# A change to a kernel

A Trainium2 kernel in raw Bass. Each change is traced through the code before it is run; then its result is given, and at the end why.

## The inputs

From the reference program:

~~~python
kernel_name = 'mk_gps_d2_gnn_r8_ed2c9f'
~~~

The reference program's inputs, by name, type and shape:

~~~text
x: float32 [1250, 512]
src: int32 [40000]
dst: int32 [40000]
L0_gnn_gamma: float32 [3, 512]
L0_gnn_beta: float32 [3, 512]
L0_gnn_W: float32 [3, 512, 512]
L0_gnn_b: float32 [3, 512]
L0_mix_Wqkv: float32 [512, 1536]
L0_mix_Wout: float32 [512, 512]
L0_mix_bout: float32 [512]
L0_ffn_gate_w: float32 [16, 512]
L0_ffn_re_w1: float32 [16, 512, 256]
L0_ffn_re_b1: float32 [16, 256]
L0_ffn_re_w2: float32 [16, 256, 512]
L0_ffn_re_b2: float32 [16, 512]
L0_ffn_se_w1: float32 [2, 512, 256]
L0_ffn_se_b1: float32 [2, 256]
L0_ffn_se_w2: float32 [2, 256, 512]
L0_ffn_se_b2: float32 [2, 512]
L1_gnn_W1: float32 [512, 1024]
L1_gnn_a_src1: float32 [4, 256]
L1_gnn_a_dst1: float32 [4, 256]
L1_gnn_b1: float32 [1024]
L1_gnn_W2: float32 [1024, 1024]
L1_gnn_a_src2: float32 [4, 256]
L1_gnn_a_dst2: float32 [4, 256]
L1_gnn_b2: float32 [1024]
L1_gnn_Wfc: float32 [1024, 512]
L1_gnn_bfc: float32 [512]
L1_mix_Wqkv: float32 [1536, 512]
L1_mix_temperature: float32 [8, 1, 1]
L1_mix_Wproj: float32 [512, 512]
L1_mix_bproj: float32 [512]
L1_ffn_gate_w: float32 [512, 16]
L1_ffn_gate_b: float32 [16]
L1_ffn_shared_w1: float32 [512, 768]
L1_ffn_shared_b1: float32 [768]
L1_ffn_shared_w2: float32 [384, 512]
L1_ffn_shared_b2: float32 [512]
L1_ffn_shared_act: float32 [5]
L1_ffn_expert_w1: float32 [16, 512, 768]
L1_ffn_expert_b1: float32 [16, 768]
L1_ffn_expert_w2: float32 [16, 384, 512]
L1_ffn_expert_b2: float32 [16, 512]
L1_ffn_expert_act: float32 [16, 5]
~~~

## The kernel

This version passes the check below. Parts that the changes do not touch are left out, as marked.

~~~python
from contextlib import ExitStack
import concourse.bass as bass
import numpy as np
from concourse import mybir
from concourse.alu_op_type import AluOpType as ALU
ACT = mybir.ActivationFunctionType
AX_X = mybir.AxisListType.X
F32 = mybir.dt.float32
F16 = mybir.dt.float16
BF16 = mybir.dt.bfloat16
I32 = mybir.dt.int32
U16 = mybir.dt.uint16
P = 128
NODES = 1250
TS = 125
NT = NODES // TS
D = 512
KT = D // P
CHUNKS = [(0, 500), (500, 500), (1000, 250)]
# ... lines 20 to 23 left out
GROUP = 4
# ... lines 25 to 32 stand in the diff
    return (top * NODES + NE * (slots - 1)) // slots
HEADS = 4
HC = 256
class Arena:
    def __init__(self, whole, start, end):
        self.whole, self.at, self.end = whole, start, end
    def take(self, words, parts=P):
        a = self.at
        self.at += words
        assert self.at <= self.end, (self.at, self.end)
        return self.whole[0:parts, a:a + words]
# ... lines 44 to 48 left out
    def sem(name):
        taken.append(nc.alloc_semaphore(name=f"{name}_{stage}"))
        return taken[-1]
# ... lines 52 to 59 left out
def bcast_mid(ap, n):
    return ap.unsqueeze(1).to_broadcast([ap.shape[0], n, ap.shape[1]])
def bcast_last(ap, n):
    return ap.unsqueeze(2).to_broadcast([ap.shape[0], ap.shape[1], n])
def stage_setup(nc, st, x):
    with ExitStack() as ctx:
        sem = stage_semaphores(nc, ctx)
        x_loaded, zeroed = sem("x_loaded"), sem("zeroed")
        block = ctx.enter_context(nc.Block())
        @block.sync
        def _(sp):
            sp.dma_start(st.res3, x.rearrange("(t p) d -> p t d", p=TS)).then_inc(x_loaded, 16)
            sp.wait_ge(x_loaded, 16)
# ... lines 73 to 88 stand in the diff
        def _(dve):
# ... lines 90 to 96 left out
def stage_layernorm(nc, st, ar, kept=None):
    stats = ar.take(NT * 6, TS).rearrange("p (t s) -> p t s", s=6)
    moments = ar.take(NT * 2, TS).rearrange("p (t s) -> p t s", s=2)
    std, rstd, shift = (ar.take(NT, TS) for _ in range(3))
    NB = 3 if kept is None else NT
    normed = ar.take(3 * D, TS).rearrange("p (b d) -> p b d", b=3) if kept is None else kept
    with ExitStack() as ctx:
        sem = stage_semaphores(nc, ctx)
# ... lines 105 to 109 left out
        def _(dve):
# ... lines 111 to 116 left out
            dve.reciprocal(rstd, std).then_inc(rstd_ready, 1)
# ... lines 118 to 121 left out
            dve.wait_ge(rstd_ready, 2)
# ... lines 123 to 129 stand in the diff
            for t in range(NT):
# ... lines 131 to 145 left out
def stage_mix(nc, st, ar, wqkv, wout, bout, temperature=None):
# ... lines 147 to 166 left out
        sem = stage_semaphores(nc, ctx)
        w_loaded, wo_loaded, b_loaded, t_loaded, raw_loaded = (
            sem("w_loaded"), sem("wo_loaded"), sem("b_loaded"), sem("t_loaded"),
            [sem(f"raw_loaded{b}") for b in range(RAWS)])
# ... lines 171 to 392 left out
    rows = ar.take(2 * NODES, TS).rearrange("p (b n) -> p b n", b=2)
# ... lines 394 to 397 left out
        sem = stage_semaphores(nc, ctx)
        edges_loaded, nodes_ready, ends_ready = sem("edges_loaded"), sem("nodes_ready"), sem("ends_ready")
        edges_turned, least_ready, step, bound_ready = (
            sem("edges_turned"), sem("least_ready"), sem("step"), sem("bound_ready"))
        iota_ready, zeros_ready, hot_ready, hot_free = (
            sem("iota_ready"), sem("zeros_ready"), sem("hot_ready"), sem("hot_free"))
        rows_summed, rows_copied, rows_turned, counts_placed = (
            sem("rows_summed"), sem("rows_copied"), sem("rows_turned"), sem("counts_placed"))
# ... lines 406 to 570 left out
def stage_graph(nc, st, ar, gamma, beta, weights, bias):
# ... lines 572 to 586 left out
    X = st.turned
    fc = [(f, c) for f in range(KT) for c in range(3)]
    with ExitStack() as ctx:
        sem = stage_semaphores(nc, ctx)
        w_loaded, w_used, par_loaded = sem("w_loaded"), sem("w_used"), sem("par_loaded")
        step, deg_ready, root_ready, diag_ready, row_spread, row_ready = (
            sem("step"), sem("deg_ready"), sem("root_ready"), sem("diag_ready"), sem("row_spread"), sem("row_ready"))
# ... lines 594 to 597 left out
        final_turned, added, par_turned, own_set, own_free = (
            sem("final_turned"), sem("added"), sem("par_turned"), sem("own_set"), sem("own_free"))
# ... lines 600 to 743 left out
    top, shared, shared_weight, swiglu = 4, 2, 0.5, False
    slots, early = P, 3
    ff, blocks, w1_cols = 256, 2, 256
    gate_w, gate_b = "L0_ffn_gate_w", None
    w1, b1, w2, b2 = "L0_ffn_re_w1", "L0_ffn_re_b1", "L0_ffn_re_w2", "L0_ffn_re_b2"
    sw1, sb1, sw2, sb2 = "L0_ffn_se_w1", "L0_ffn_se_b1", "L0_ffn_se_w2", "L0_ffn_se_b2"
class L1_EXPERTS:
    top, shared, shared_weight, swiglu = 2, 1, 1.0, True
    slots, early = P, 1
    ff, blocks, w1_cols = 384, 3, 768
    gate_w, gate_b = "L1_ffn_gate_w", "L1_ffn_gate_b"
    w1, b1, w2, b2 = "L1_ffn_expert_w1", "L1_ffn_expert_b1", "L1_ffn_expert_w2", "L1_ffn_expert_b2"
    sw1, sb1, sw2, sb2 = "L1_ffn_shared_w1", "L1_ffn_shared_b1", "L1_ffn_shared_w2", "L1_ffn_shared_b2"
# ... lines 757 to 760 left out
    w1, w2, b1 = rt.slot_parts(rt.ring[:, RING_EXPERTS - 1 - e % RING_EXPERTS, :])
# ... lines 762 to 766 left out
def stage_experts(nc, st, ar, kind, ins, kept, out=None):
    total = NE + kind.shared
    rt = State()
    rt.most_pairs = most_pairs(kind)
    W, F = kind.w1_cols, kind.blocks
    SLOT = KT * W + F * D + W
    rt.ring = ar.whole[:, ar.end - RING_EXPERTS * SLOT:ar.end].rearrange("p (r n) -> p r n", r=RING_EXPERTS)
    rt.slot_parts = lambda slot: (slot[:, 0:KT * W].rearrange("p (k n) -> p k n", k=KT),
                                  slot[:, KT * W:KT * W + F * D].rearrange("p (f n) -> p f n", f=F),
# ... lines 776 to 798 stand in the diff
    combine, bias1, act5, clamps = rt.combine, rt.bias1, rt.act5, rt.clamps
    w1, w2 = rt.shared_w1, rt.shared_w2
    comb = combine.rearrange("p (t e) -> p t e", t=NT)
    gw_rows = ar.take(D, NE)
    gw = ar.take(KT * NE).rearrange("p (k e) -> p k e", k=KT)
# ... lines 804 to 814 stand in the diff
    SLOTS, MAX_PAIRS = kind.slots, rt.most_pairs
    LEVELS = -(-NODES // SLOTS)
    levels = ar.take(LEVELS, TS)
    over = ar.take(NE * LEVELS, TS).rearrange("p (e m) -> p e m", e=NE)
    steps, ends_a, ends_b, base = (ar.take(NE, TS) for _ in range(4))
    step_no, ended = ar.take(2 * MAX_PAIRS, TS), ar.take(2 * MAX_PAIRS * NE, TS)
# ... lines 821 to 824 left out
    slot_f = ar.take(kind.top * NT, TS).rearrange("p (k t) -> p k t", k=kind.top)
# ... lines 826 to 833 stand in the diff
    NU = len(units)
    if SW:
# ... lines 836 to 839 left out
        b1g = bias1.rearrange("p (m x) -> p m x", m=2)
    else:
# ... lines 842 to 847 stand in the diff
        gw_loaded, gb_loaded, b_loaded, act_loaded, gw_turned, gw_placed = (
            sem("gw_loaded"), sem("gb_loaded"), sem("b_loaded"), sem("act_loaded"), sem("gw_turned"), sem("gw_placed"))
        logits_made, logits_placed, logits_ready = sem("logits_made"), sem("logits_placed"), sem("logits_ready")
# ... lines 851 to 860 stand in the diff
        block = ctx.enter_context(nc.Block())
        @block.sync
        def _(sp):
            if kind.gate_b:
                sp.dma_start(gw, ins[kind.gate_w].rearrange("(k p) e -> p k e", p=P)).then_inc(gw_loaded, 16)
                sp.dma_start(gb, ins[kind.gate_b].unsqueeze(0).to_broadcast([TS, NE])).then_inc(gb_loaded, 16)
                sp.dma_start(act5[:, 0:NE * 5].rearrange("p (o x) -> p o x", o=1),
                             ins[kind.act].rearrange("e a -> (e a)").unsqueeze(0).unsqueeze(0)
                             .to_broadcast([P, 1, NE * 5])).then_inc(act_loaded, 16)
                sp.dma_start(act5[:, NE * 5:],
# ... lines 871 to 879 stand in the diff
                sp.dma_start(w1[n], s1[n].rearrange("(k p) n -> p k n", p=P)).then_inc(w1_loaded[n], 16)
            for n in range(kind.shared):
                sp.dma_start(w2[n], s2[n].rearrange("(k p) n -> p k n", p=P)).then_inc(w2_loaded, 16)
# ... lines 883 to 890 stand in the diff
        @block.gpsimd
        def _(pool):
            pool.memset(comb[:, :, NE:total], kind.shared_weight).then_inc(shared_set, 1)
# ... lines 894 to 910 stand in the diff
# ... lines 911 to 921 left out
            for t in range(NT):
                pe.wait_ge(logits_placed, t // 4 + 1)
# ... lines 924 to 930 stand in the diff
                    last = pe.transpose(st.bank[4][:, m * NB:(m + 1) * NB], halves[:, m, :], st.ident[0:NB, 0:NB])
# ... lines 932 to 950 left out
            pe.wait_ge(comb_ready, 1)
            pe.wait_ge(shared_set, 1)
            pe.wait_ge(up_taken, TAKES * NU)
            for t in range(NT):
                c, at = t // 4, (t % 4) * TS
                last = pe.transpose(st.bank[1 + c][0:total, at:at + TS], comb[:, t, :], st.ident[0:TS, 0:TS])
            last.then_inc(comb_turned, 1)
            pe.wait_ge(w2_loaded, 16 * (kind.shared + 2))
# ... lines 959 to 965 stand in the diff
                bank = st.bank[DOWN[t % len(DOWN)]]
                for n in range(kind.shared):
# ... lines 968 to 973 left out
        def _(act):
# ... lines 975 to 993 left out
            for m, (n, c, f) in enumerate(units):
                c0, cn = CHUNKS[c]
                act.wait_ge(up_ready, m + 1)
                if SW:
                    if m == 0:
# ... lines 999 to 1005 stand in the diff
                                   bias=b1g[:, 1, col:col + 1]).then_inc(up_taken, 1)
# ... lines 1007 to 1013 stand in the diff
                    act.nop().then_inc(up_taken, 1)
                    if m == COUNT_AFTER:
                        act.wait_ge(soft, 5)
                        act.activation(logits, logits, ACT.Exp).then_inc(exp_ready, 1)
# ... lines 1018 to 1024 left out
        def find_places(dve):
            done = [0]
            def link(ins):
                done[0] += 1
# ... lines 1029 to 1035 stand in the diff
            for t in range(NT):
                link(dve.tensor_tensor(run[:, t + 1, :], run[:, t, :], per_tile[:, t, :], ALU.add))
# ... lines 1038 to 1045 left out
            link(dve.tensor_scalar(base, base, float(SLOTS), None, ALU.mult))
            link(dve.tensor_tensor(place_f, within, run[:, 0:NT, :], ALU.add))
# ... lines 1048 to 1059 stand in the diff
            link(dve.tensor_copy(rt.expert_of, expert_f))
# ... lines 1061 to 1079 left out
        def _(dve):
# ... lines 1081 to 1103 left out
            dve.tensor_reduce(top1, logits, AX_X, ALU.max).then_inc(step, 1)
            dve.wait_ge(step, 1)
            dve.tensor_tensor(probs, logits, bcast_last(top1, NE), ALU.subtract).then_inc(step, 1)
            dve.wait_ge(exp_ready, 1)
            dve.tensor_reduce(total_p, probs, AX_X, ALU.add).then_inc(step, 1)
            dve.wait_ge(step, 3)
            dve.reciprocal(total_p, total_p).then_inc(step, 1)
# ... lines 1111 to 1145 stand in the diff
            if SW:
                dve.wait_ge(clamp_step, 5)
# ... lines 1148 to 1156 left out
                def mix(m):
# ... lines 1158 to 1165 left out
                    dve.scalar_tensor_tensor(out=hid[n][:, f, c0:c0 + cn], in0=U, scalar=own[:, 2:3], in1=S,
                                             op0=ALU.add, op1=ALU.mult).then_inc(hid_ready, 1)
                for m in range(NU):
                    clip(m)
# ... lines 1170 to 1176 stand in the diff
                                         op0=ALU.mult, op1=ALU.add).then_inc(down_added, 1)
def stage_attention(nc, st, ar, ins):
    slots_w = ar.take(5 * NT * ONCOL, TS)
    st.slots = slots_w.rearrange("p (s t d) -> p s t d", s=5, t=NT)
    region = ar.take(2 * NT * (NODES // 2))
    rows = ar.take(4 * NODES)
    st.turned = rows.rearrange("p (k n) -> p k n", k=KT)
    spare = ar.take(2 * NODES)
    st.brow = ar.take(HEADS * HC, TS)
    diag = ar.take(8 * TS, TS).rearrange("p (b n) -> p b n", b=2)
    small = [ar.take(NT * HEADS, TS).rearrange("p (t h) -> p t h", t=NT) for _ in range(6)]
    st.top_own, st.top_all, st.top_col, st.top_diag = (
        ar.take(HEADS, TS), ar.take(HEADS, TS), ar.take(1, HEADS), ar.take(HEADS, HEADS))
# ... lines 1190 to 1196 left out
    at = 8 * HEADS * HC
# ... lines 1198 to 1211 left out
        sem = stage_semaphores(nc, ctx)
# ... lines 1213 to 1230 left out
            def turn(t):
                if t >= 2:
                    pe.wait_ge(tile_placed, 2 * (t - 1))
                for k in range(8):
                    last = turn_tile(pe, st, t, k, st.bank[4 + 2 * (t % 2) + k // 4], (k % 4) * TS)
                    if k % 4 == 3:
                        last.then_inc(tile_turned, 1)
# ... lines 1238 to 1300 left out
        sem = stage_semaphores(nc, ctx)
# ... lines 1302 to 1440 left out
        sem = stage_semaphores(nc, ctx)
        w_loaded, b_loaded, res_biased = sem("w_loaded"), sem("b_loaded"), sem("res_biased")
# ... lines 1443 to 1455 left out
            def turn(t):
                if t >= 2:
                    pe.wait_ge(tile_placed, 2 * (t - 1))
                for k in range(8):
                    last = turn_tile(pe, st, t, k, st.bank[4 + 2 * (t % 2) + k // 4], (k % 4) * TS)
                    if k % 4 == 3:
                        last.then_inc(tile_turned, 1)
# ... lines 1463 to 1491 left out
def stage_routed(nc, st, ar, kind, ins, rt, out):
    F, W, SW = kind.blocks, kind.w1_cols, kind.swiglu
    R = RING_EXPERTS
# ... lines 1495 to 1512 stand in the diff
        clamps = rt.clamps.rearrange("p (m x) -> p m x", m=2)
        gate, up, sig = ([ar.take(F * P) for _ in range(2)] for _ in range(3))
    UP = [[0, 1], [2, 3]] if SW else [[0], [2]]
# ... lines 1516 to 1530 stand in the diff
            return eng.value_load(rt.pairs[0:1, 0:1], min_val=1, max_val=rt.most_pairs - 1)
# ... lines 1532 to 1535 left out
        sums = rt.sums
        @block.sync
        def _(sp):
# ... lines 1539 to 1544 left out
            sp.wait_ge(all_added, 1)
            if out is None:
                sp.dma_start(st.res3, sums[1:NODES + 1, :].rearrange("(t p) d -> p t d", p=TS)).then_inc(sums_read, 16)
            else:
                sp.dma_start(out, sums[1:NODES + 1, :]).then_inc(sums_read, 16)
# ... lines 1550 to 1582 stand in the diff
                for b in (1, 0):
                    tile(i, i * 2 + (2 - b), b)
# ... lines 1585 to 1590 stand in the diff
            def turn(g, b, loads):
                pe.wait_ge(rows_loaded[b], loads)
                pe.wait_ge(xt_placed, g + 1)
                for k in range(KT):
                    last = pe.transpose(st.bank[XT][:, k * P:(k + 1) * P], rows[b][:, k * P:(k + 1) * P], st.ident)
                last.then_inc(rows_turned, 1)
# ... lines 1597 to 1627 left out
            more = more_pairs(pe)
# ... lines 1629 to 1639 left out
            turn_hidden(g, 1)
# ... lines 1641 to 1648 stand in the diff
            def squash(g, b):
# ... lines 1650 to 1652 left out
                else:
# ... lines 1654 to 1671 stand in the diff
                for b in (1, 0):
                    g = i * 2 + (2 - b)
# ... lines 1674 to 1703 stand in the diff
                    dve.wait_ge(up_ready, g * PARTS + (h + 1))
# ... lines 1705 to 1707 left out
                own.then_inc(up_biased, 1)
            def swiglu(g, b):
# ... lines 1710 to 1722 left out
                dve.scalar_tensor_tensor(out=hid[b], in0=up[b], scalar=own_act[b][:, 2:3], in1=sig[b],
# ... lines 1724 to 1730 stand in the diff
            if SW:
                swiglu(0, 0)
            more = more_pairs(dve)
            with dve.Fori(0, more) as i:
                for b in (1, 0):
                    g = i * 2 + (2 - b)
                    bias(g, b)
                    place(g + 1, 1 - b)
                    if SW:
                        swiglu(g, b)
            g = more * 2 + 1
# ... lines 1742 to 1748 stand in the diff
        whole = ctx.enter_context(nc.sbuf_tensor("arena", [P, words], F32))
        st = State()
        st.bank = [ctx.enter_context(nc.psum_tensor(f"bank{i}", [P, 512], F32)) for i in range(8)]
        st.bank = [b[:, :] for b in st.bank]
        held = Arena(whole, 0, DYN)
        st.res3 = held.take(NT * D, TS).rearrange("p (t d) -> p t d", d=D)
# ... lines 1755 to 1771 stand in the diff
        st.counts_words = ar.take(NT * NODES, TS)
        st.counts = st.counts_words.rearrange("p (t n) -> p t n", t=NT)
        st.turned = ar.take(KT * NODES).rearrange("p (k n) -> p k n", k=KT)
# ... lines 1775 to 1779 left out
        st.in_deg, st.out_deg = own.take(NT, TS), own.take(NT, TS)
        stage_adjacency(nc, st, Arena(whole, own.at, words), ins["src"], ins["dst"])
        stage_graph(nc, st, Arena(whole, own.at, words), ins["L0_gnn_gamma"], ins["L0_gnn_beta"],
# ... lines 1783 to 1789 stand in the diff
        own.take(5 * NT * ONCOL + 2 * NT * (NODES // 2))
        st.turned = own.take(KT * NODES).rearrange("p (k n) -> p k n", k=KT)
        free = SplitArena(whole, [(DYN, own.at - KT * NODES), (own.at, words)])
        stage_layernorm(nc, st, Arena(whole, own.at, words))
        stage_mix(nc, st, free, ins["L1_mix_Wqkv"], ins["L1_mix_Wproj"],
                  ins["L1_mix_bproj"], ins["L1_mix_temperature"])
# ... lines 1796 to 1802 stand in the diff
    def __init__(self, whole, ranges):
        self.parts = [Arena(whole, a, b) for a, b in ranges]
    def take(self, words, parts=P):
        for a in self.parts:
            if a.at + words <= a.end:
                return a.take(words, parts)
        raise AssertionError("no room")
# ... lines 1810 to 1822 left out
~~~

## The check

Each version is built for the chip and then run in the instruction-level simulator with its race detector on. The run must end, and the outputs must be finite and agree with the reference within bounds. A version can fail by a data race, a semaphore race, a deadlock, NaN or inf, wrong values, a read of memory that it has not written, or a refusal by the build. The simulator fills memory that was never written with NaN and refuses most reads of bytes that still belong to an earlier tile. The race detector takes semaphore waits and drains, with what follows from them, as order. Queue order serves between TensorE's matmuls and transposes, except in the row-tile case below; on another engine it does not order a compute instruction's write after an earlier compute instruction's read, whatever the distance. It also counts as data races, when nothing orders them, two engines on one PSUM bank and 32-partition quadrant, reads included; two matmuls from different row tiles of one tiling mode into one bank and quadrant; and two Pool instructions in which different Q7 cores both read or both write the same 16 partitions, the cores being counted from each operand's start partition. A wait on an engine's compute instruction covers its earlier compute instructions. Most reads of SBUF or PSUM bytes last written under another tensor's name are refused, padding included.

## Change 1, to the kernel above

~~~diff
--- before.py
+++ after.py
@@ -25,8 +25,9 @@
 EPS = 1e-5
 ONCOL = 257
 NE = 16
-ROW = 532
+ROW = D + NE
 RING_EXPERTS = 3
+AHEAD = 4
 def most_pairs(kind):
     return (routed_steps(kind.top, kind.slots) + 1) // 2
 def routed_steps(top, slots):
@@ -73,16 +74,12 @@
         @block.gpsimd
         def _(pool):
             pool.memset(st.ident, 0.0).then_inc(zeroed, 1)
-            pool.memset(st.tri, 0.0).then_inc(zeroed, 1)
             pool.memset(st.before, 0.0).then_inc(zeroed, 1)
-            pool.wait_ge(zeroed, 3)
+            pool.wait_ge(zeroed, 2)
             pool.affine_select(out=st.before, in_=st.before, compare_op=ALU.is_ge, fill=1.0,
                                base=0, pattern=[[-1, TS]], channel_multiplier=1)
             pool.affine_select(out=st.ident, in_=st.ident, compare_op=ALU.not_equal, fill=1.0,
                                base=0, pattern=[[-1, P]], channel_multiplier=1)
-            tri = st.tri.rearrange("p (e j) -> p e j", j=16)
-            pool.affine_select(out=tri, in_=tri, compare_op=ALU.is_ge, fill=1.0,
-                               base=0, pattern=[[-1, 16], [1, 16]], channel_multiplier=0)
             pool.iota(st.iota16, pattern=[[1, NODES]], base=0, channel_multiplier=0,
                       allow_small_or_imprecise_dtypes=True)
         @block.vector
@@ -123,7 +120,7 @@
             for t in range(NT):
                 if t >= NB:
                     dve.wait_ge(turned_ready, t - 2)
-                dve.tensor_scalar(normed[:, t % NB, 0:D], st.res3[:, t, :], rstd[:, t:t + 1],
+                dve.tensor_scalar(normed[:, t % NB, :], st.res3[:, t, :], rstd[:, t:t + 1],
                                   shift[:, t:t + 1], ALU.mult, ALU.add).then_inc(normed_ready, 1)
         @block.tensor
         def _(pe):
@@ -776,23 +773,25 @@
                                   slot[:, KT * W + F * D:SLOT])
     rt.w1_loaded, rt.w2_loaded, rt.sums_set = (
         nc.alloc_semaphore(name=f"{what}_{kind.top}") for what in ("w1_loaded", "w2_loaded", "sums_set"))
-    rt.routed, rt.sums = st.routed[0 if out is None else 1], st.sums
+    rt.table, rt.sums = st.table, st.sums
     rt.combine = ar.take(NT * total, TS)
-    rt.bias1 = ar.take(total * kind.w1_cols // P)
+    rt.bias1 = ar.take(kind.shared * kind.w1_cols // P)
     rt.act5 = ar.take(total * 5) if kind.swiglu else None
     rt.clamps = ar.take(total * 4) if kind.swiglu else None
-    rt.place = ar.take(kind.top * NT, TS).bitcast(I32).rearrange("p (k t) -> p k t", k=kind.top)
+    rt.row_of = ar.take((2 * rt.most_pairs + AHEAD) * 2).bitcast(I32).rearrange("p (g w) -> p g w", w=2)
+    rt.first_rows = ar.take(2).bitcast(I32)
+    rt.gather_rows = [ar.take(ROW) for _ in range(2)]
+    rt.rows_loaded = [nc.alloc_semaphore(name=f"rows_loaded{b}_{kind.top}") for b in range(2)]
     rt.expert_of, rt.ring_of = (ar.take(2 * rt.most_pairs, TS).bitcast(I32) for _ in range(2))
     rt.done_by = ar.take(NE, TS).bitcast(I32)
     rt.landed_by = [ar.take(2 * rt.most_pairs, TS).bitcast(I32) for _ in range(2)]
     rt.pairs = ar.take(1, TS).bitcast(I32)
-    rt.scattered = nc.alloc_semaphore(name=f"scattered_{kind.top}")
     rt.rows = kept
     own = ar if out is None else Arena(ar.whole, *st.counts16_at)
     rt.shared_w1 = [own.take(KT * kind.w1_cols).rearrange("p (k n) -> p k n", k=KT) for _ in range(kind.shared)]
     rt.shared_w2 = [own.take(kind.blocks * D).rearrange("p (f n) -> p f n", f=kind.blocks) for _ in range(kind.shared)]
     stage_front(nc, st, Arena(ar.whole, ar.at, ar.end - kind.early * SLOT), kind, ins, rt)
-    stage_routed(nc, st, SplitArena(ar.whole, [(DYN, DYN + KT * NODES + NT * ROW), (ar.at, ar.end - RING_EXPERTS * SLOT)]),
+    stage_routed(nc, st, SplitArena(ar.whole, [(DYN, DYN + KT * NODES + NT * D), (ar.at, ar.end - RING_EXPERTS * SLOT)]),
                  kind, ins, rt, out)
 def stage_front(nc, st, ar, kind, ins, rt):
     total, F, SW = NE + kind.shared, kind.blocks, kind.swiglu
@@ -804,11 +803,22 @@
     gb = ar.take(NE, TS)
     logits, probs, picked = (ar.take(NT * NE, TS).rearrange("p (t e) -> p t e", t=NT) for _ in range(3))
     top1, total_p = ar.take(NT, TS), ar.take(NT, TS)
-    above, equal = (ar.take(NT * NE * NE, TS).rearrange("p (t e j) -> p t e j", t=NT, e=NE) for _ in range(2))
     comb_t = ar.take(NODES, total)
     logits_t = comb_t[0:NE, :]
     grid = lambda: ar.take(NT * NE, TS).rearrange("p (t e) -> p t e", t=NT)
-    rank, place_f, pick = grid(), grid(), grid()
+    left, place_f, pick, desc = grid(), grid(), grid(), grid()
+    chosen = [grid() for _ in range(kind.top)]
+    best, best_desc = ar.take(NT, TS), ar.take(NT, TS)
+    TILES = 2 * rt.most_pairs
+    lanes = ar.take(P, TS)
+    token = ar.take(2 * NT, TS).rearrange("p (w t) -> p w t", w=2)
+    tile_f, lane_f = (ar.take(kind.top * NT, TS).rearrange("p (k t) -> p k t", k=kind.top) for _ in range(2))
+    is_lane = ar.take(kind.top * NT * P // 2, TS).bitcast(BF16).rearrange("p (k t n) -> p k t n", k=kind.top, t=NT)
+    is_tile = ar.take(NT * TILES, TS).rearrange("p (t n) -> p t n", t=NT)
+    of_tile = ar.take(kind.top * NT * TILES, TS).bitcast(BF16).rearrange("p (k t w n) -> p k t w n", k=kind.top, t=NT, w=2)
+    from_row, to_row, no_token = ar.take(TILES), ar.take(TILES), ar.take(TILES)
+    spare_row = ar.take(1)
+    first_rows = rt.first_rows
     mask_flat = ar.take(NT * NE, TS)
     mask = mask_flat.rearrange("p (t e) -> p t e", t=NT)
     run = ar.take((NT + 1) * NE, TS).rearrange("p (t e) -> p t e", t=NT + 1)
@@ -826,8 +836,8 @@
     b2 = ar.take(D, total)
     brow_w = 2 * P if SW else P
     per = kind.w1_cols // brow_w
-    b1_rows = ar.take(brow_w, total * per)
-    NB = total * per
+    NB = kind.shared * per
+    b1_rows = ar.take(brow_w, NB)
     exps = ar.take(total * 2).rearrange("p (e m) -> p e m", m=2) if SW else None
     hid = [ar.take(F * NODES).rearrange("p (f n) -> p f n", f=F) for _ in range(kind.shared)]
     units = [(n, c, f) for n in range(kind.shared) for c in range(len(CHUNKS)) for f in range(F)]
@@ -842,6 +852,7 @@
         UP = [(1,), (2,), (3,)]
     COUNT_AFTER = 2 if SW else 4
     DOWN = [4, 5, 6, 7]
+    ROWS_AT = 3
     TAKES = len(UP[0])
     with ExitStack() as ctx:
         sem = stage_semaphores(nc, ctx)
@@ -851,10 +862,12 @@
         b1_turned, b1_placed, step, exp_ready, comb_ready = (
             sem("b1_turned"), sem("b1_placed"), sem("step"), sem("exp_ready"), sem("comb_ready"))
         shared_set, comb_turned, comb_placed = sem("shared_set"), sem("comb_turned"), sem("comb_placed")
-        soft, clamp_step, chain = sem("soft"), sem("clamp_step"), sem("chain")
+        soft, clamp_step, chain, ranked = sem("soft"), sem("clamp_step"), sem("chain"), sem("ranked")
         w1_loaded, w2_loaded = [sem(f"w1_loaded{n}") for n in range(kind.shared)], sem("w2_loaded")
-        counted, counts_used, iotas_ready, mask_ready, slots_known = (
-            sem("counted"), sem("counts_used"), sem("iotas_ready"), sem("mask_ready"), sem("slots_known"))
+        counted, counts_used, iotas_ready, mask_ready = (
+            sem("counted"), sem("counts_used"), sem("iotas_ready"), sem("mask_ready"))
+        table_set, marks_ready, rows_found, rows_known, first_copied, knowing = (
+            sem("table_set"), sem("marks_ready"), sem("rows_found"), sem("rows_known"), sem("first_copied"), sem("knowing"))
         up_ready, up_taken, hid_ready = sem("up_ready"), sem("up_taken"), sem("hid_ready")
         gate_ready, up_clipped, sig_ready, mixed = sem("gate_ready"), sem("up_clipped"), sem("sig_ready"), sem("mixed")
         down_ready, down_added = sem("down_ready"), sem("down_added")
@@ -871,9 +884,8 @@
                              ins[kind.sact].unsqueeze(0).to_broadcast([P, 5])).then_inc(act_loaded, 16)
             else:
                 sp.dma_start(gw_rows, ins[kind.gate_w]).then_inc(gw_loaded, 16)
-            sp.dma_start(b1_rows[0:NE * per, :], ins[kind.b1].rearrange("e (f n) -> (e f) n", n=brow_w)).then_inc(b_loaded, 16)
             sb1 = ins[kind.sb1].rearrange("(f n) -> f n", n=brow_w) if SW else ins[kind.sb1].rearrange("e (f n) -> (e f) n", n=brow_w)
-            sp.dma_start(b1_rows[NE * per:NB, :], sb1).then_inc(b_loaded, 16)
+            sp.dma_start(b1_rows, sb1).then_inc(b_loaded, 16)
             s1 = [ins[kind.sw1]] if SW else [ins[kind.sw1][n] for n in range(kind.shared)]
             s2 = [ins[kind.sw2]] if SW else [ins[kind.sw2][n] for n in range(kind.shared)]
             for n in range(kind.shared):
@@ -883,8 +895,12 @@
             sp.dma_start(b2[0:NE, :], ins[kind.b2]).then_inc(w2_loaded, 16)
             sb2 = ins[kind.sb2].unsqueeze(0) if SW else ins[kind.sb2]
             sp.dma_start(b2[NE:total, :], sb2).then_inc(w2_loaded, 16)
+            sp.dma_start(rt.table[1:NODES + 1, 0:D].rearrange("(t p) d -> p t d", p=TS), rt.rows).then_inc(table_set, 16)
             for e in range(kind.early):
                 load_expert(sp, rt, kind, ins, e)
+            sp.wait_ge(comb_ready, 1)
+            sp.dma_start(rt.table[1:NODES + 1, D:ROW].rearrange("(t p) e -> p t e", p=TS),
+                         comb[:, :, 0:NE]).then_inc(table_set, 16)
             for t in range(NT):
                 sp.wait_ge(down_added, t + 1)
                 sp.dma_start(rt.sums[1 + t * TS:1 + (t + 1) * TS, :], st.res3[:, t, :]).then_inc(rt.sums_set, 16)
@@ -894,17 +910,26 @@
             for out, by in ((levels, SLOTS), (step_no, 1), (even, 2)):
                 pool.iota(out, pattern=[[by, out.shape[1]]], base=0, channel_multiplier=0,
                           allow_small_or_imprecise_dtypes=True).then_inc(iotas_ready, 1)
-            pool.iota(rt.rows[:, :, D], pattern=[[TS, NT]], base=1, channel_multiplier=1,
+            pool.iota(lanes, pattern=[[1, P]], base=0, channel_multiplier=0,
                       allow_small_or_imprecise_dtypes=True).then_inc(iotas_ready, 1)
-            pool.wait_ge(iotas_ready, 4)
-            pool.wait_ge(slots_known, 1)
-            pool.wait_ge(st.routed_zeroed, 16 * len(st.made_rows))
-            for k in range(kind.top):
-                for t in range(NT):
-                    pool.indirect_dma_start(
-                        out=rt.routed, out_offset=bass.IndirectOffsetOnAxis(
-                            ap=rt.place[:, k, t:t + 1].bitcast(mybir.dt.uint32), axis=0),
-                        in_=rt.rows[:, t, :], in_offset=None).then_inc(rt.scattered, 16)
+            pool.iota(desc, pattern=[[0, NT], [-1, NE]], base=NE, channel_multiplier=0,
+                      allow_small_or_imprecise_dtypes=True).then_inc(iotas_ready, 1)
+            pool.iota(token[:, 0, :], pattern=[[1, NT]], base=1, channel_multiplier=0,
+                      allow_small_or_imprecise_dtypes=True).then_inc(iotas_ready, 1)
+            pool.iota(token[:, 1, :], pattern=[[0, NT]], base=0, channel_multiplier=1,
+                      allow_small_or_imprecise_dtypes=True).then_inc(iotas_ready, 1)
+            pool.iota(spare_row, pattern=[[0, 1]], base=NODES + 1, channel_multiplier=1,
+                      allow_small_or_imprecise_dtypes=True).then_inc(iotas_ready, 1)
+            pool.wait_ge(rows_known, 1)
+            pool.wait_ge(table_set, 32)
+            for b in range(2):
+                pool.tensor_copy(first_rows[:, b:b + 1], rt.row_of[:, b, 1:2]).then_inc(first_copied, 1)
+            pool.wait_ge(first_copied, 2)
+            for b in range(2):
+                pool.indirect_dma_start(
+                    out=rt.gather_rows[b], out_offset=None, in_=rt.table,
+                    in_offset=bass.IndirectOffsetOnAxis(ap=first_rows[:, b:b + 1].bitcast(mybir.dt.uint32), axis=0)
+                    ).then_inc(rt.rows_loaded[b], 16)
         @block.tensor
         def _(pe):
             pe.wait_ge(gw_loaded, 16)
@@ -924,7 +949,7 @@
                 last = pe.transpose(st.bank[0][0:TS, t * NE:(t + 1) * NE], logits_t[:, t * TS:(t + 1) * TS],
                                     st.ident[0:NE, 0:NE])
             last.then_inc(logits_ready, 1)
-            pe.wait_ge(b_loaded, 32)
+            pe.wait_ge(b_loaded, 16)
             if SW:
                 halves = b1_rows.rearrange("p (n m) -> p m n", m=2)
                 for m in range(2):
@@ -959,7 +984,17 @@
             pe.wait_ge(counts_used, 1)
             pe.wait_ge(b1_placed, 1)
             pe.wait_ge(comb_placed, 3)
-            for t in range(NT):
+            def find_rows():
+                pe.wait_ge(marks_ready, 1)
+                for k in range(kind.top):
+                    for t in range(NT):
+                        last = pe.matmul(st.bank[0][:, 0:2 * TILES], is_lane[:, k, t, :],
+                                         of_tile[:, k, t].rearrange("p w n -> p (w n)"),
+                                         start=(k == 0 and t == 0), stop=(k == kind.top - 1 and t == NT - 1))
+                last.then_inc(rows_found, 1)
+            for t in range(NT):
+                if t == ROWS_AT:
+                    find_rows()
                 pe.wait_ge(hid_ready, NU - F * (2 - t // 4))
                 if t >= len(DOWN):
                     pe.wait_ge(down_added, t - len(DOWN) + 1)
@@ -999,7 +1034,7 @@
                         act.wait_ge(act_loaded, 32)
                     if m >= RING:
                         act.wait_ge(hid_ready, m - RING + 1)
-                    col = NE * F + f
+                    col = f
                     act.activation(gate[:, m % RING, 0:cn], st.bank[UP[m % 2][0]][:, 0:cn], ACT.Identity,
                                    bias=b1g[:, 0, col:col + 1]).then_inc(up_taken, 1)
                     act.activation(up[:, m % RING, 0:cn], st.bank[UP[m % 2][1]][:, 0:cn], ACT.Identity,
@@ -1007,7 +1042,7 @@
                     if m >= RING - 1:
                         sigmoid(m - RING + 1)
                 else:
-                    col = (NE + n) * F + f
+                    col = n * F + f
                     act.activation(hid[n][:, f, c0:c0 + cn], st.bank[UP[m % 3][0]][:, 0:cn], ACT.Gelu,
                                    bias=bias1[:, col:col + 1]).then_inc(hid_ready, 1)
                     act.wait_ge(hid_ready, m + 1)
@@ -1029,7 +1064,6 @@
                 ins.then_inc(chain, 1)
                 dve.wait_ge(chain, done[0])
             dve.wait_ge(counted, 1)
-            dve.wait_ge(iotas_ready, 4)
             per_tile = st.bank[7][0:TS, 0:NT * NE].rearrange("p (t e) -> p t e", t=NT)
             within = st.bank[6][0:TS, 0:NT * NE].rearrange("p (t e) -> p t e", t=NT)
             link(dve.memset(run[:, 0, :], 0.0))
@@ -1048,12 +1082,18 @@
             dve.nop().then_inc(counts_used, 1)
             link(dve.tensor_tensor(place_f, place_f, bcast_mid(base, NT), ALU.add))
             for k in range(kind.top):
-                link(dve.scalar_tensor_tensor(out=pick, in0=rank, scalar=float(k), in1=place_f,
-                                              op0=ALU.is_equal, op1=ALU.mult))
+                link(dve.tensor_tensor(pick, chosen[k], place_f, ALU.mult))
                 link(dve.tensor_reduce(slot_f[:, k, :], pick, AX_X, ALU.add))
-            link(dve.tensor_copy(rt.place, slot_f))
-            link(dve.tensor_copy(rt.rows[:, :, D + 1:D + 1 + NE], comb[:, :, 0:NE]))
-            dve.nop().then_inc(slots_known, 1)
+            link(dve.tensor_scalar(tile_f, slot_f, 1.0 / P, 8388608.0 - 0.5 + 0.5 / P, ALU.mult, ALU.add))
+            link(dve.tensor_scalar(tile_f, tile_f, -8388608.0, None, ALU.add))
+            link(dve.scalar_tensor_tensor(out=lane_f, in0=tile_f, scalar=-float(P), in1=slot_f,
+                                          op0=ALU.mult, op1=ALU.add))
+            for k in range(kind.top):
+                link(dve.tensor_tensor(is_lane[:, k], bcast_mid(lanes, NT), bcast_last(lane_f[:, k, :], P), ALU.is_equal))
+                link(dve.tensor_tensor(is_tile, bcast_mid(step_no, NT), bcast_last(tile_f[:, k, :], TILES), ALU.is_equal))
+                for w in range(2):
+                    link(dve.tensor_tensor(of_tile[:, k, :, w, :], is_tile, bcast_last(token[:, w, :], TILES), ALU.mult))
+            dve.nop().then_inc(marks_ready, 1)
             link(dve.tensor_tensor(ended, bcast_last(step_no, NE), bcast_mid(ends, 2 * MAX_PAIRS), ALU.is_ge))
             link(dve.tensor_reduce(expert_f, ended, AX_X, ALU.add))
             link(dve.tensor_scalar(expert_f, expert_f, float(NE - 1), None, ALU.min))
@@ -1111,35 +1151,38 @@
             dve.wait_ge(step, 4)
             dve.tensor_tensor(probs, probs, bcast_last(total_p, NE), ALU.mult).then_inc(step, 1)
             dve.wait_ge(step, 5)
-            this = probs.unsqueeze(3).to_broadcast([TS, NT, NE, NE])
-            that = probs.unsqueeze(2).to_broadcast([TS, NT, NE, NE])
-            dve.tensor_tensor(above, that, this, ALU.is_gt).then_inc(step, 1)
-            dve.tensor_tensor(equal, that, this, ALU.is_equal).then_inc(step, 1)
-            dve.wait_ge(step, 7)
-            tri = st.tri.rearrange("p (e j) -> p e j", j=NE).unsqueeze(1).to_broadcast([TS, NT, NE, NE])
-            dve.tensor_tensor(equal, equal, tri, ALU.mult).then_inc(step, 1)
-            dve.wait_ge(step, 8)
-            dve.tensor_tensor(above, above, equal, ALU.add).then_inc(step, 1)
-            dve.wait_ge(step, 9)
-            dve.tensor_reduce(rank, above, AX_X, ALU.add).then_inc(step, 1)
-            dve.wait_ge(step, 10)
-            dve.tensor_scalar(mask, rank, float(kind.top), None, ALU.is_lt).then_inc(mask_ready, 1)
-            dve.tensor_scalar(picked, rank, float(kind.top), None, ALU.is_lt).then_inc(soft, 1)
+            dve.wait_ge(iotas_ready, 8)
+            turns = [0]
+            def turn(ins):
+                turns[0] += 1
+                ins.then_inc(ranked, 1)
+                dve.wait_ge(ranked, turns[0])
+            for k in range(kind.top):
+                now = left if k else probs
+                turn(dve.tensor_reduce(best, now, AX_X, ALU.max))
+                if k == 0:
+                    turn(dve.tensor_copy(top1, best))
+                turn(dve.tensor_tensor(pick, now, bcast_last(best, NE), ALU.is_equal))
+                turn(dve.tensor_tensor(pick, pick, desc, ALU.mult))
+                turn(dve.tensor_reduce(best_desc, pick, AX_X, ALU.max))
+                turn(dve.tensor_tensor(chosen[k], pick, bcast_last(best_desc, NE), ALU.is_equal))
+                turn(dve.scalar_tensor_tensor(out=left, in0=chosen[k], scalar=-4.0, in1=now,
+                                              op0=ALU.mult, op1=ALU.add))
+            dve.tensor_scalar(mask, left, -1.0, None, ALU.is_lt).then_inc(mask_ready, 1)
+            dve.tensor_scalar(picked, left, -1.0, None, ALU.is_lt).then_inc(soft, 1)
             if SW:
                 dve.wait_ge(soft, 2)
                 dve.tensor_tensor(picked, picked, probs, ALU.mult).then_inc(soft, 1)
                 dve.wait_ge(soft, 3)
             else:
-                dve.tensor_reduce(top1, probs, AX_X, ALU.max).then_inc(soft, 1)
-                dve.wait_ge(soft, 3)
-                dve.tensor_tensor(logits, probs, bcast_last(top1, NE), ALU.subtract).then_inc(soft, 2)
+                dve.tensor_tensor(logits, probs, bcast_last(top1, NE), ALU.subtract).then_inc(soft, 3)
                 dve.wait_ge(exp_ready, 2)
                 dve.tensor_tensor(picked, picked, logits, ALU.mult).then_inc(soft, 1)
                 dve.wait_ge(soft, 6)
             dve.tensor_reduce(total_p, picked, AX_X, ALU.add).then_inc(step, 1)
-            dve.wait_ge(step, 11)
+            dve.wait_ge(step, 6)
             dve.reciprocal(total_p, total_p).then_inc(step, 1)
-            dve.wait_ge(step, 12)
+            dve.wait_ge(step, 7)
             dve.tensor_tensor(comb[:, :, 0:NE], picked, bcast_last(total_p, NE), ALU.mult).then_inc(comb_ready, 1)
             dve.wait_ge(comb_ready, 1)
             find_places(dve)
@@ -1170,7 +1213,28 @@
                     if m >= 1:
                         mix(m - 1)
                 mix(NU - 1)
-            for t in range(NT):
+            def know_rows():
+                found = st.bank[0][:, 0:2 * TILES].rearrange("p (w n) -> p w n", w=2)
+                dve.wait_ge(rows_found, 1)
+                known = [0]
+                def link(ins):
+                    known[0] += 1
+                    ins.then_inc(knowing, 1)
+                    dve.wait_ge(knowing, known[0])
+                link(dve.tensor_scalar(no_token, found[:, 0, :], 0.5, None, ALU.is_lt))
+                link(dve.tensor_scalar(from_row, found[:, 0, :], float(TS), 1.0 - TS, ALU.mult, ALU.add))
+                link(dve.tensor_tensor(from_row, from_row, found[:, 1, :], ALU.add))
+                link(dve.tensor_scalar(from_row, from_row, 0.0, None, ALU.max))
+                link(dve.scalar_tensor_tensor(out=to_row, in0=no_token, scalar=spare_row, in1=from_row,
+                                              op0=ALU.mult, op1=ALU.add))
+                link(dve.memset(rt.row_of[:, 0:AHEAD, 0:1], 0))
+                link(dve.memset(rt.row_of[:, TILES:TILES + AHEAD, 1:2], 0))
+                link(dve.tensor_copy(rt.row_of[:, AHEAD:AHEAD + TILES, 0], to_row))
+                link(dve.tensor_copy(rt.row_of[:, 0:TILES, 1], from_row))
+                dve.nop().then_inc(rows_known, 1)
+            for t in range(NT):
+                if t == ROWS_AT + 2:
+                    know_rows()
                 dve.wait_ge(down_ready, t + 1)
                 dve.scalar_tensor_tensor(out=st.res3[:, t, :], in0=st.bank[DOWN[t % len(DOWN)]][0:TS, :],
                                          scalar=kind.shared_weight, in1=st.res3[:, t, :],
@@ -1495,18 +1559,16 @@
     TILES = 2 * rt.most_pairs
     PARTS = 2 if SW else 1
     WP = W // PARTS
-    rows = [ar.take(ROW) for _ in range(2)]
+    rows, rows_loaded = rt.gather_rows, rt.rows_loaded
     xt = [ar.take(KT * P).rearrange("p (k n) -> p k n", k=KT) for _ in range(2)]
     W2_AT, B1_AT = KT * W, KT * W + F * D
     biased = [ar.take(W) for _ in range(2)]
+    first_rows = rt.first_rows
     hid = [ar.take(F * P) for _ in range(2)]
     ht = [ar.take(F * P).rearrange("p (f n) -> p f n", f=F) for _ in range(2)]
     y = [ar.take(D) for _ in range(2)]
-    spare_row = ar.take(1)
-    taken_by = ar.take(1)
-    to_row = ar.take(TILES + 2).bitcast(I32)
-    weight = ar.take(TILES + 2)
-    own_row = [ar.take(1).bitcast(I32) for _ in range(2)]
+    weight = ar.take(TILES)
+    own_row = [ar.take(2).bitcast(I32) for _ in range(2)]
     if SW:
         own_act = [ar.take(5) for _ in range(2)]
         own_clamp = [ar.take(4).rearrange("p (m a) -> p m a", m=2) for _ in range(2)]
@@ -1516,15 +1578,14 @@
     HT, XT, DOWN = 4, 5, [6, 7]
     with ExitStack() as ctx:
         sem = stage_semaphores(nc, ctx)
-        rows_loaded = [sem("rows_loaded_even"), sem("rows_loaded_odd")]
         w1_loaded, w2_loaded, sums_read = rt.w1_loaded, rt.w2_loaded, sem("sums_read")
-        rows_turned, xt_placed, row_known = sem("rows_turned"), sem("xt_placed"), sem("row_known")
-        spare_set, up_ready, up_biased, hid_ready = sem("spare_set"), sem("up_ready"), sem("up_biased"), sem("hid_ready")
+        rows_turned, xt_placed, rows_used = sem("rows_turned"), sem("xt_placed"), sem("rows_used")
+        up_ready, up_biased, hid_ready = sem("up_ready"), sem("up_biased"), sem("hid_ready")
         hid_turned, ht_placed, down_ready, y_made = (
             sem("hid_turned"), sem("ht_placed"), sem("down_ready"), sem("y_made"))
         own_set, clipped, sig_ready, mixed = sem("own_set"), sem("clipped"), sem("sig_ready"), sem("mixed")
-        row_copied, all_added = sem("row_copied"), sem("all_added")
-        loads_over, add_begun = sem("loads_over"), sem("add_begun")
+        row_copied, all_added, first_copied = sem("row_copied"), sem("all_added"), sem("first_copied")
+        add_begun, gather_begun = sem("add_begun"), sem("gather_begun")
         landed = [nc.alloc_semaphore(name=f"landed{b}_{kind.top}") for b in range(2)]
         block = ctx.enter_context(nc.Block())
         def more_pairs(eng):
@@ -1550,33 +1611,49 @@
             sp.wait_ge(sums_read, 16)
         @block.gpsimd
         def _(pool):
-            pool.iota(spare_row, pattern=[[0, 1]], base=NODES + 1, channel_multiplier=1,
-                      allow_small_or_imprecise_dtypes=True).then_inc(spare_set, 1)
-            pool.wait_ge(rt.sums_set, 16 * NT)
-            def know_row(g, b, column):
-                pool.wait_ge(row_known, g + 1)
-                pool.tensor_copy(own_row[b], column).then_inc(row_copied, 1)
+            def know_row(b, pair):
+                pool.tensor_copy(own_row[b], pair).then_inc(row_copied, 1)
+            def gather(g, b):
+                pool.wait_ge(rows_used, g + 3)
+                pool.wait_ge(row_copied, g + 2)
+                pool.nop().then_inc(gather_begun, 1)
+                pool.indirect_dma_start(
+                    out=rows[b], out_offset=None, in_=rt.table,
+                    in_offset=bass.IndirectOffsetOnAxis(ap=own_row[b][:, 1:2].bitcast(mybir.dt.uint32), axis=0)
+                    ).then_inc(rows_loaded[b], 16)
             def add_rows(g, b):
                 pool.wait_ge(y_made, g + 3)
-                pool.wait_ge(row_copied, g + 2)
                 pool.nop().then_inc(add_begun, 1)
                 pool.indirect_dma_start(
-                    out=sums, out_offset=bass.IndirectOffsetOnAxis(ap=own_row[b].bitcast(mybir.dt.uint32), axis=0),
+                    out=sums, out_offset=bass.IndirectOffsetOnAxis(ap=own_row[b][:, 0:1].bitcast(mybir.dt.uint32), axis=0),
                     in_=y[b], in_offset=None, compute_op=ALU.add).then_inc(landed[b], 16)
             def tile(i, g, b):
                 earlier = [pool.value_load(rt.landed_by[odd][0:1, bass.ds(g, 1)], min_val=16, max_val=16 * TILES)
                            for odd in range(2)]
+                pool.wait_ge(rows_loaded[b], i * 16 + (48 - 16 * b))
                 pool.wait_ge(landed[b], i * 16 + (16 - 16 * b))
-                know_row(g, b, to_row[:, bass.ds(g, 1)])
+                know_row(b, rt.row_of[:, bass.ds(g + AHEAD, 1), :].rearrange("p a w -> p (a w)"))
+                gather(g, b)
                 for odd in range(2):
                     pool.wait_ge(landed[odd], earlier[odd])
                 add_rows(g, b)
             pool.nop().then_inc(row_copied, 1)
-            know_row(0, 0, to_row[:, 0:1])
-            add_rows(0, 0)
-            know_row(1, 1, to_row[:, 1:2])
-            pool.wait_ge(landed[0], 16)
-            add_rows(1, 1)
+            for b in range(2):
+                pool.wait_ge(rows_loaded[b], 16)
+                pool.tensor_copy(first_rows[:, b:b + 1], rt.row_of[:, 2 + b, 1:2]).then_inc(first_copied, 1)
+                pool.wait_ge(first_copied, b + 1)
+                pool.wait_ge(rows_used, b + 1)
+                pool.indirect_dma_start(
+                    out=rows[b], out_offset=None, in_=rt.table,
+                    in_offset=bass.IndirectOffsetOnAxis(ap=first_rows[:, b:b + 1].bitcast(mybir.dt.uint32), axis=0)
+                    ).then_inc(rows_loaded[b], 16)
+            pool.wait_ge(rt.sums_set, 16 * NT)
+            for g in range(2):
+                know_row(g, rt.row_of[:, g + AHEAD, :])
+                gather(g, g)
+                if g:
+                    pool.wait_ge(landed[0], 16)
+                add_rows(g, g)
             tile(0, 2, 0)
             more = more_pairs(pool)
             with pool.Fori(1, more) as i:
@@ -1585,6 +1662,7 @@
             tile(more, more * 2 + 1, 1)
             for b in range(2):
                 pool.wait_ge(landed[b], more * 16 + 16)
+                pool.wait_ge(rows_loaded[b], more * 16 + 48)
             pool.nop().then_inc(all_added, 1)
         @block.tensor
         def _(pe):
@@ -1641,8 +1719,6 @@
             bring_down(g, 1)
         @block.scalar
         def _(act):
-            def load(g, b):
-                act.dma_start(rows[b], rt.routed[bass.ds(g * P, P), :]).then_inc(rows_loaded[b], 16)
             def place_hidden(g, b):
                 act.wait_ge(hid_turned, g + 1)
                 act.copy(ht[b].rearrange("p f n -> p (f n)"), st.bank[HT][:, 0:F * P]).then_inc(ht_placed, 1)
@@ -1654,18 +1730,12 @@
                     act.wait_ge(up_biased, g + 3)
                     act.activation(hid[b], biased[b], ACT.Gelu).then_inc(hid_ready, 1)
             def weigh(g, b):
-                act.wait_ge(row_known, g + 1)
+                act.wait_ge(rows_used, g + 1)
                 act.wait_ge(row_copied, g + 2)
                 act.wait_ge(down_ready, g + 2)
                 act.activation(y[b], st.bank[DOWN[b]], ACT.Copy, scale=weight[:, bass.ds(g, 1)]).then_inc(y_made, 1)
-            act.wait_ge(rt.scattered, 16 * kind.top * NT)
-            load(0, 0)
-            load(1, 1)
             act.nop().then_inc(ht_placed, 1)
             act.nop().then_inc(y_made, 2)
-            for b in range(2):
-                act.wait_ge(row_known, b + 1)
-                load(2 + b, b)
             squash(0, 0)
             more = more_pairs(act)
             with act.Fori(0, more) as i:
@@ -1674,30 +1744,19 @@
                     place_hidden(g - 1, 1 - b)
                     squash(g, b)
                     weigh(g - 1, 1 - b)
-                    act.wait_ge(row_known, g + 2)
-                    load(g + 3, 1 - b)
             g = more * 2 + 1
             place_hidden(g - 1, 0)
             squash(g, 1)
             weigh(g - 1, 0)
             place_hidden(g, 1)
             weigh(g, 1)
-            for b in range(2):
-                act.wait_ge(rows_loaded[b], more * 16 + 32)
-                act.nop().then_inc(loads_over, 1)
         @block.vector
         def _(dve):
             def place(g, b):
                 e = expert_of(dve, g)
                 dve.wait_ge(rows_turned, g + 1)
                 dve.tensor_copy(xt[b].rearrange("p k n -> p (k n)"), st.bank[XT]).then_inc(xt_placed, 1)
-                token = rows[b][:, D:D + 1]
-                if not (isinstance(g, int) and g == 0):
-                    dve.wait_ge(row_known, g)
-                dve.tensor_scalar(taken_by, token, 0.0, spare_row, ALU.is_equal, ALU.mult).then_inc(own_set, 1)
-                dve.tensor_copy(weight[:, bass.ds(g, 1)], rows[b][:, bass.ds(e + (D + 1), 1)])
-                dve.wait_ge(own_set, g + 1)
-                dve.tensor_tensor(to_row[:, bass.ds(g, 1)], taken_by, token, ALU.add).then_inc(row_known, 1)
+                dve.tensor_copy(weight[:, bass.ds(g, 1)], rows[b][:, bass.ds(e + D, 1)]).then_inc(rows_used, 1)
             def bias(g, b):
                 r = ring_of(dve, g)
                 for h in range(PARTS):
@@ -1724,7 +1783,6 @@
                                          op0=ALU.add, op1=ALU.mult).then_inc(hid_ready, 1)
             dve.nop().then_inc(xt_placed, 1)
             dve.nop().then_inc(up_biased, 2)
-            dve.wait_ge(spare_set, 1)
             place(0, 0)
             place(1, 1)
             bias(0, 0)
@@ -1742,7 +1800,7 @@
             bias(g, 1)
             if SW:
                 swiglu(g, 1)
-DYN = 12790
+DYN = 12534
 def build(nc, ins, out):
     with ExitStack() as ctx:
         words = 53200
@@ -1755,17 +1813,16 @@
         st.ident = held.take(P)
         st.ones = held.take(P)
         st.blockmask = held.take(P)
-        st.tri = held.take(256, TS)
         st.eps, st.eps6 = held.take(1), held.take(1)
         st.inv = held.take(2, TS)
         st.iota16 = held.take(NODES // 2, EC).bitcast(F16)
         st.counts16_at = (held.at, held.at + NT * NODES // 2)
         st.counts16 = held.take(NT * NODES // 2, TS).bitcast(U16).rearrange("p (t n) -> p t n", t=NT)
         st.before = held.take(TS, TS)
-        st.routed = [nc.dram_tensor(f"routed_rows{n}", (P * (most_pairs(kind) * 2 + 2), ROW), F32, kind="Internal").ap()
-                     for n, kind in enumerate((L0_EXPERTS, L1_EXPERTS))]
-        st.sums = nc.dram_tensor("token_sums", (P * (-(-(NODES + 1 + P) // P)), D), F32, kind="Internal").ap()
-        st.made_rows = [(made, ROW) for made in st.routed] + [(st.sums, D)]
+        TABLE = P * (-(-(NODES + 1 + P) // P))
+        st.table = nc.dram_tensor("token_rows", (TABLE, ROW), F32, kind="Internal").ap()
+        st.sums = nc.dram_tensor("token_sums", (TABLE, D), F32, kind="Internal").ap()
+        st.made_rows = [(st.table, ROW), (st.sums, D)]
         st.routed_zeroed = nc.alloc_semaphore(name="routed_zeroed")
         stage_setup(nc, st, ins["x"])
         ar = Arena(whole, DYN, words)
@@ -1783,7 +1840,7 @@
                     ins["L0_gnn_W"], ins["L0_gnn_b"])
         ar = Arena(whole, DYN, words)
         st.turned = ar.take(KT * NODES).rearrange("p (k n) -> p k n", k=KT)
-        kept = ar.take(NT * ROW, TS).rearrange("p (t d) -> p t d", t=NT)
+        kept = ar.take(NT * D, TS).rearrange("p (t d) -> p t d", t=NT)
         stage_layernorm(nc, st, Arena(whole, ar.at, words), kept)
         stage_experts(nc, st, Arena(whole, ar.at, words), L0_EXPERTS, ins, kept)
         own = Arena(whole, DYN, words)
@@ -1796,7 +1853,7 @@
         stage_attention(nc, st, Arena(whole, DYN, words), ins)
         ar = Arena(whole, DYN, words)
         st.turned = ar.take(KT * NODES).rearrange("p (k n) -> p k n", k=KT)
-        kept = ar.take(NT * ROW, TS).rearrange("p (t d) -> p t d", t=NT)
+        kept = ar.take(NT * D, TS).rearrange("p (t d) -> p t d", t=NT)
         stage_layernorm(nc, st, Arena(whole, ar.at, words), kept)
         stage_experts(nc, st, Arena(whole, ar.at, words), L1_EXPERTS, ins, kept, out)
 class SplitArena:
~~~

### Trace

1. Hunks in order.
 - `ROW` goes from 532 to 528; `AHEAD = 4` is new.
 - Setup drops `st.tri`, and `zeroed` is awaited at 2.
 - Layernorm writes `normed[:, t % NB, :]`, since `kept` is now D wide.
 - Experts: `rt.table`, `row_of`, `first_rows`, `gather_rows` and `rows_loaded` replace `routed`, `place` and `scattered`; `bias1` shrinks to the shared experts.
 - Front buffers: `above`, `equal` and `rank` go; `left`, `chosen`, `desc`, `lanes`, `token`, `is_lane` and `of_tile` come.
 - Front SP writes the table in two DMAs on `table_set`. Pool makes eight iotas and gathers tiles 0 and 1. PE adds `find_rows` into bank 0. DVE ranks by repeated maximum and adds `know_rows`.
 - Routed stage: Pool gathers later tiles, ACT's loads go, and DVE's `place` only copies xt and weight and increments `rows_used`.
 - `DYN` drops by 256; the DRAM tensors become `token_rows` and `token_sums`.

2. Setup: two memsets remain and the wait is 2. `held` loses 256 words and 12790 - 256 = 12534, which closes the size.

3. Does the table write race with its zeroing, now that `pool.wait_ge(st.routed_zeroed, ...)` is gone? The zeroing lines are left out. The visible SP stream already wrote `rt.sums`, also in `made_rows`, without that wait, and the removed Pool wait was not upstream of `down_added`. Printed lines show neither an order nor its absence, so nothing certain follows here.

4. Table contents: rows 1 to 1250 of 1408. `table_set` receives 16 from the features and 16 from `comb`, which is issued after `comb_ready`. Pool waits for 32, the full sum. The Trainium skill's DMA page says that only the full increment means all data landed; 32 over two DMAs satisfies it.

5. Ranking: every link waits on `ranked`. `desc` runs 16 down to 1, so ties choose the lowest index. `left` falls by 4 where chosen, and mask is `left < -1`. `iotas_ready` has 3 + 5 = 8 increments and the wait is 8. In the non-SW branch `soft` goes 1, then +3 = 4; Exp waits for 5 as before, and the other mask instruction is on its own semaphore. Does 5 still arrive? The old sum was 1 + 1 + 2 = 4 plus an increment somewhere in left-out lines; the new sum before Exp is also 1 + 3 = 4, so the count is unchanged.

6. Steps: 5 before ranking, `total_p` makes 6, the reciprocal 7. The waits are 6 and 7.

7. Tile and lane: slot/128 plus 8388608 - 0.5 + 0.5/128 rounds to the floor. Token parts are at most 124, exact in bf16. `find_rows` writes bank 0 on TensorE as one group, after the earlier logits uses. `know_rows` reads after `rows_found`. The row is 125*(t+1) - 124 + p = 1 + 125t + p, right; an empty slot clamps to 0 and goes to the spare row. Each of these links waits.

8. `row_of` has TILES + 4 pairs. Word 0 of entry g+4 is the target of tile g; word 1 is the source of tile g+4. The first four word 0s and last four word 1s are zeroed, so all are written.

9. Routed stage, how many times does `rows_used` rise? It is a new semaphore, so no unchanged line can name it. Its only increment is in `place`: `dve.tensor_copy(weight[...]).then_inc(rows_used, 1)`. DVE runs `place(0, 0)` and `place(1, 1)`, then `Fori(0, more)` with g = 2i+1 and 2i+2 and `place(g + 1, 1 - b)`. For i = 0 these are tiles 2 and 3; for i = more-1 they are 2more and 2more+1. The tail, `g = more * 2 + 1`, has only `bias` and `swiglu`. The total is 2more + 2.

10. Loads before the loop: tile b in the front gives 16. Tiles 2 and 3 wait for `rows_loaded[b]` 16 and `rows_used` b+1, giving 32. `gather(0, 0)` loads tile 4 after `rows_used` 3, hence after tile 2 was turned and placed, giving 48. The start is sound; PE and DVE can reach tile 2 without this gather.

11. Is `own_row` overwritten while its gather still reads it? `tile(0, 2, 0)` waits for `rows_loaded[0]` 48 and `landed[0]` 16 before `know_row`. For i = 1, b = 1, g = 3 the wait is 48, and for g = 4, b = 0 it is 64, the loads of tiles 0, 2, 4 and 6. That closes reuse in the middle.

12. Last trips. Pool runs `Fori(1, more)`, with g up to 2(more-1)+2 = 2more, then `tile(more, more * 2 + 1, 1)`. Exclusive bounds agree with the final `landed[b]` wait of 16more+16, which is more+1 adds per parity. Each `tile` calls `gather(g, b)` unconditionally, and `gather` begins with `pool.wait_ge(rows_used, g + 3)`.

13. Put g = 2more: the wait is 2more+3, while step 9 gives 2more+2 at the very end. With more = 1 there are four placed tiles 0 to 3, so `rows_used` ends at 4; `tile(0, 2, 0)` calls `gather(2, 0)`, which waits for 5. With more = 10 the count ends at 22 and `gather(20, 0)` waits for 23. Could the initial nops supply the missing one? They increment `xt_placed`, `up_biased`, `row_copied`, `ht_placed`, `y_made` and `down_ready`, none of them `rows_used`.

14. What hangs: the gather precedes `add_rows` in `tile`, so the add for tile 2more is not issued, `all_added` never rises, and SP stops at `sp.wait_ge(all_added, 1)`. No later increment breaks the wait, as DVE has no more `place` calls.

15. Weighing: the end count's shortfall is independent of timing and data, and L0's expert stage meets it first. The zeroing order of step 3 remains only possible, with its lines left out; the accesses traced on either side of it close. The forecast is a hang on Pool in the last two gathers.

Verdict before the run: it deadlocks (chance of passing: 4 in 100).

### Result

The version deadlocked.

~~~text
DeadlockException: Deadlock detected!
simulate(): machine quiescent with 5 timeline(s) still parked — deadlock:
  The program has branches, so an instruction said to be still to come may never run.
  Core 0: PL is stuck at I-4980 (EventSemaphore, just before kernel.py:1620): rows_used_4570 (Sem239) is 48 and must be >= 49. Everything found on this core that adds to it has run; DVE I-5869 (TensorCopy, kernel.py:1759) is the last in program order.
  Core 0: ACT is stuck at I-5683 (EventSemaphore, just before kernel.py:1736): row_copied_4570 (Sem251) is 48 and must be >= 49. PL I-4903 (TensorCopy, kernel.py:1615) adds 1 on each pass of its loop, and PL is stuck in that loop at I-4980; 2 more instructions would add to it.
  Core 0: SP is stuck at I-4772 (DMACopy, kernel.py:1608): all_added_4570 (Sem252) is 0 and must be >= 1. PL I-5067 (EventSemaphore) would add 1, but comes 33 instructions after I-4980, where PL is stuck.
  Core 0: DVE is stuck at I-5923 (EventSemaphore, just before kernel.py:109): barrier_Pool_Activation_PE_DVE_SP_release (Sem97) is 0 and must be >= 1. PL I-5928 (EventSemaphore, just before kernel.py:57) would add 4, but comes 37 instructions after I-4980, where PL is stuck; 10 more instructions would add to it.
  Core 0: PE is stuck at I-5921 (EventSemaphore, just before kernel.py:132): barrier_Pool_Activation_PE_DVE_SP_release (Sem97) is 0 and must be >= 1. PL I-5928 (EventSemaphore, just before kernel.py:57) would add 4, but comes 37 instructions after I-4980, where PL is stuck; 10 more instructions would add to it.
~~~

## Trying a fix

Step 13 found this fault. Pool's `rows_used` of 48 against 49 is its 2more+2 against 2more+3 with `more` 23, in `gather(46, 0)`. ACT's `row_copied` wait, 48 against 49, is `weigh(47, 1)`, and SP's `all_added` is step 14's. DVE must supply the last two counts.

~~~diff
--- before.py
+++ after.py
@@ -1798,4 +1798,6 @@
                         swiglu(g, b)
             g = more * 2 + 1
+            dve.wait_ge(rows_used, g + 1)
+            dve.nop().then_inc(rows_used, 2)
             bias(g, 1)
             if SW:
~~~

The total becomes 2more+4, which meets the waits of both last gathers. The added wait keeps the nop's count behind every real `place`. The surplus gathers stay inside `row_of`, whose last index 2more+5 is at most TILES+3, and the final `rows_loaded` waits of 16more+48 already count them. The risk is a second fault in the L1 expert stage, which the run had not reached. Chance of passing: 86 in 100.

The patched version passed the check.

The run confirms that two more counts on `rows_used` end the hang and that no second fault followed, the L1 stage included; the patched version was not run on a chip. The patch cures the fault. It holds `bias(g, 1)` behind the last `place` and keeps four gathers that load past the last tile. Pool could instead skip the last two, with the final `rows_loaded` wait at `more * 16 + 32`.

## Why change 1 failed

The deciding rule is the code's own count: a wait above a semaphore's final total is never met. A chip would hang too; the Trainium skill on debugging hangs names unsatisfiable semaphore waits as a cause. Before the change, ACT prefetched with `act.wait_ge(row_known, g + 2)`, in the loop alone. Its largest g asked for exactly the number of placements, so the last wait was met.

The trace in hindsight. The forecast was right, and steps 9, 12 and 13 decided it. Step 15's expectation of L0 also holds: more = 23 exceeds L1's limit of 17, while L0 allows 26.

Steps 3 and 5 rest on left-out lines. Step 7's "rounds to the floor" is false in fp32. The Trainium skill says an instruction immediate is fp32, where 8388608 - 0.5 + 0.5/128 becomes 8388607.5, so a slot of 0 would give -0.5. The patched version keeps that line, and its simulator pass does not settle the chip; on a chip this is not run.

To carry over. When a prefetch that waits on a consumer's counter runs in every trip, compare the counter's final total with the wait of the last trips, where the prefetch reaches beyond the last tile consumed.
